# A change to a kernel

A Trainium2 kernel in raw Bass. Each change is traced through the code before it is run; then its result is given, and at the end why.

## The inputs

From the reference program:

~~~python
kernel_name = 'mk_sandwich_d1_jaxref_r4_44d4f3'
~~~

The reference program's inputs, by name, type and shape:

~~~text
L0_attn_hidden_states: float32 [2, 1024, 512]
L0_attn_Wq: float32 [512, 512]
L0_attn_bq: float32 [512]
L0_attn_Wk: float32 [512, 512]
L0_attn_bk: float32 [512]
L0_attn_Wv: float32 [512, 512]
L0_attn_bv: float32 [512]
L0_ffn_Wg: float32 [512, 8]
L0_ffn_W1: float32 [8, 512, 704]
L0_ffn_W3: float32 [8, 512, 704]
L0_ffn_W2: float32 [8, 704, 512]
L0_ffn_sw1: float32 [512, 704]
L0_ffn_sw3: float32 [512, 704]
L0_ffn_sw2: float32 [704, 512]
~~~

## The kernel

This version passes the check below. Parts that the changes do not touch are left out, as marked.

~~~python
from contextlib import ExitStack
import concourse.bass as bass
from concourse import mybir
ALU = mybir.AluOpType
ACT = mybir.ActivationFunctionType
AXX = mybir.AxisListType.X
F32 = mybir.dt.float32
F32R = mybir.dt.float32r
BF16 = mybir.dt.bfloat16
U32 = mybir.dt.uint32
P = 128
T = 2048
SEQ = 1024
D = 512
HEADS = 16
HD = 32
NB = 8
E = 8
H = 704
CAP = 256
TOP = 62
EPS = 1e-5
# ... lines 23 to 28 stand in the diff
class Slot:
    def __init__(self, sem):
        self.sem, self.count = sem, 0
    def next(self):
        self.count += 16
        return Mark(self.sem, self.count)
class Ring:
    def __init__(self, bufs, slots=None, first=()):
        self.bufs, self.n = bufs, -1
        self.busy = [list(first) for _ in bufs]
        self.slots = slots
    def take(self):
        self.n += 1
        i = self.n % len(self.bufs)
        free, self.busy[i] = self.busy[i], []
        return i, self.bufs[i], free
class Queues:
    def __init__(self, sems):
        self.q = {e: [] for e in ("pe", "dve", "act", "pool", "sp")}
        self.sem = sems
        self.count = {e: 0 for e in sems}
    def do(self, e, fn, after=(), mark=True):
        inc = None
        out = None
        if mark:
            self.count[e] += 1
            inc = (self.sem[e], 1)
            out = Mark(self.sem[e], self.count[e])
        self.q[e].append((tuple(after), fn, inc))
        return out
    def dma(self, e, slot, fn, after=()):
        m = slot.next()
        self.q[e].append((tuple(after), fn, (slot.sem, 16)))
        return m
    def emit(self, e, eng):
        reached = {}
        for after, fn, inc in self.q[e]:
            need = {}
            for m in after:
                if m is not None and m.count > need.get(id(m.sem), (0, None))[0]:
# ... lines 69 to 74 left out
            if inc is not None:
                ins.then_inc(inc[0], inc[1])
def sandwich(nc, x, wq, bq, wk, bk, wv, bv, wg, w1, w3, w2, s1, s3, s2, out):
    xf = x.rearrange("b t d -> (b t) d")
# ... lines 79 to 85 stand in the diff
    shd = nc.dram_tensor("scr_sh", (T, D), F32, kind="Internal").ap()
    xdd = nc.dram_tensor("scr_xd", (E * CAP, D), F32, kind="Internal").ap()
    h2d = nc.dram_tensor("scr_h2", (T // 2, D), F32, kind="Internal").ap()
    oed = nc.dram_tensor("scr_oe", (E * CAP, D), F32, kind="Internal").ap()
    qrows = qtok.rearrange("t (h d) -> (t h) d", d=HD)
    crows = ctxd.rearrange("t (h d) -> (t h) d", d=HD)
    with ExitStack() as top:
        sems = {e: top.enter_context(nc.semaphore(f"s_{e}")) for e in ("pe", "dve", "act", "pool")}
        Q = Queues(sems)
        do, dma = Q.do, Q.dma
        names = iter(range(1000))
        def slot():
# ... lines 98 to 105 stand in the diff
            if e == "act":
                return do(e, lambda g: g.activation(dst, src, ACT.Copy), after)
            return do(e, lambda g: g.tensor_copy(dst, src), after)
        def tt(dst, a, b, op, after, e="dve"):
            return do(e, lambda g: g.tensor_tensor(dst, a, b, op), after)
        def ts(dst, a, s1_, s2_, op0, op1, after, e="dve"):
            if op1 is None:
                return do(e, lambda g: g.tensor_scalar(dst, a, s1_, None, op0), after)
            return do(e, lambda g: g.tensor_scalar(dst, a, s1_, s2_, op0, op1), after)
        def act(dst, src, fn, after, **kw):
            return do("act", lambda g: g.activation(dst, src, fn, **kw), after)
        def red(dst, src, op, after):
            return do("dve", lambda g: g.tensor_reduce(dst, src, AXX, op), after)
        def mm(ps, a, b, start, stop, after=(), mark=False):
            return do("pe", lambda g: g.matmul(ps, a, b, start=start, stop=stop, skip_group_check=True),
                      after, mark=mark)
        def tr(ps, a, idn, after=(), mark=False):
            return do("pe", lambda g: g.transpose(ps, a, idn), after, mark=mark)
        def split(hi, lo, src, e_hi, after):
            a = copy(e_hi, hi, src, after)
# ... lines 126 to 132 stand in the diff
        wghl = sb(top, "wghl", [P, 4, 2, E], F32R)
        wt8 = sb(top, "wt8", [P, E])
        e256 = sb(top, "e256", [P, E])
        mhalf = sb(top, "mhalf", [P, 1])
        FG = sb(top, "FG", [P, 16], U32)
        GK = sb(top, "GK", [P, 16])
        GC = sb(top, "GC", [P, 16, HD])
# ... lines 140 to 144 left out
        STC = Ring([sb(top, f"STC{i}", [P, 16]) for i in range(4)])
        early = ExitStack()
        tri = sb(early, "tri", [P, P])
        sel = sb(early, "sel", [P, 4, 16])
        bqk = sb(early, "bqk", [P, 2, 4])
# ... lines 150 to 158 stand in the diff
        k0 = do("pool", lambda g: g.memset(mhalf[:, :], -0.5))
        m_half = k0
# ... lines 161 to 168 stand in the diff
        k0 = do("pool", lambda g: g.affine_select(out=sel[:, :, :], in_=sel[:, :, :], compare_op=ALU.is_ge, fill=0.0,
                                                  base=0, pattern=[[128, 4], [-32, 16]], channel_multiplier=1), [k0])
        m_sel = do("pool", lambda g: g.affine_select(out=sel[:, :, :], in_=sel[:, :, :], compare_op=ALU.is_ge,
                                                     fill=0.0, base=31, pattern=[[-128, 4], [32, 16]],
                                                     channel_multiplier=-1), [k0])
        for i in range(E):
            do("pool", lambda g, i=i: g.memset(wt8[:, i:i + 1], float(E - i)))
            m_e = do("pool", lambda g, i=i: g.memset(e256[:, i:i + 1], float(CAP * i)))
        m_cst = m_e
        NRM = [sb(early, f"NRM{b}", [16, SEQ]) for b in range(2)]
        TV = [sb(early, f"TV{b}", [16, 64]) for b in range(2)]
        TI = [sb(early, f"TI{b}", [16, 64], U32) for b in range(2)]
        IDF = [sb(early, f"IDF{b}", [16, 64]) for b in range(2)]
        FD = [sb(early, f"FD{b}", [16, 2, 64]) for b in range(2)]
        FS = [sb(early, f"FS{b}", [16, 2, 64]) for b in range(2)]
# ... lines 184 to 191 stand in the diff
        def load_bias():
            dma("sp", cs, lambda g: g.dma_start(bqk[:, 0, :], bq.rearrange("(c p) -> p c", p=P),
                                                allow_slow_non_contiguous=True))
            dma("sp", cs, lambda g: g.dma_start(bqk[:, 1, :], bk.rearrange("(c p) -> p c", p=P),
# ... lines 196 to 203 left out
        def product3(ps, lh, ll, rh, rl, start, stop, after=(), mark=False):
# ... lines 205 to 208 left out
        fence = []
# ... lines 210 to 232 left out
        QS = Ring(QS0, [slot() for _ in QS0])
        KS = Ring(KS0, [slot() for _ in KS0])
        VS = Ring(VS0, [slot() for _ in VS0])
        m_ig = {}
        gs_slots = [slot() for _ in range(4)]
        gm, m_gt = [], {}
# ... lines 239 to 245 left out
        heads, vq = {}, {}
        def load_head(n, after=()):
# ... lines 248 to 251 left out
            ki, kb, kfree = KS.take()
            for part, l in enumerate((0, 1, 1)):
                mq = dma("sp", QS.slots[qi], lambda g, part=part, l=l: g.dma_start(
                    f(qb[32 * part:32 * part + 32, :]), qd[l, rows, toks]), qfree + list(after))
            for part, l in enumerate((0, 1, 0)):
                mk = dma("sp", KS.slots[ki], lambda g, part=part, l=l: g.dma_start(
                    f(kb[32 * part:32 * part + 32, :]), kd[l, rows, toks]), kfree + list(after))
            heads[n] = dict(qi=qi, q=qb, ki=ki, k=kb, mq=mq, mk=mk)
        def load_v(m, after=()):
            b, q4 = divmod(m, 4)
# ... lines 262 to 279 stand in the diff
            zt = r2[:, 4, :]
            WH = sb(st, "WH", [P, 4, 3 * D], F32R)
            WL = sb(st, "WL", [P, 4, 3 * D], F32R)
            wraw = Ring([rb[:, :, i * D:(i + 1) * D] for i in range(2)], [slot(), slot()])
            stt = Ring([sb(st, f"stt{i}", [P, 16]) for i in range(4)])
            hn = Ring([CXB[1], CXB[2], sb(st, "hn", [P, D])])
# ... lines 286 to 291 stand in the diff
            pj = Ring(banks[0:4])
            tp = Ring([banks[4], banks[5]])
            ps_n = wide[:, 0:512]
            qtp = Ring([wide[:, 512:1024]])
            xload = []
            def load_x(t):
                i, b, free = xr.take()
# ... lines 299 to 364 left out
            def proj_group(g4):
# ... lines 366 to 443 left out
                for j in range(4):
                    pi, pb, pfree = pj.take()
                    for k in range(4):
                        m_p = product3(pb[:, :], HTb[:, 0, k, j * P:(j + 1) * P], HTb[:, 1, k, j * P:(j + 1) * P],
                                       WH[:, k, 2 * D:3 * D], WL[:, k, 2 * D:3 * D], k == 0, k == 3,
# ... lines 449 to 467 stand in the diff
            def topk_round(b, r):
                N_, V_, I_ = NRM[b], TV[b], TI[b]
                prev = [tk[b]["m"]] if r else list(m_nrm[2 * b:2 * b + 2])
                v8 = V_[:, 8 * r:8 * r + 8]
                i8 = I_[:, 8 * r:8 * r + 8]
                a = do("dve", lambda g: g.max(v8, N_[:, :]), prev)
                b_ = do("dve", lambda g: g.max_index(i8, v8, N_[:, :]), [a])
                if r < 7:
                    b_ = do("dve", lambda g: g.match_replace(N_[:, :], v8, N_[:, :], -1.0), [a, b_])
                tk[b]["m"] = b_
# ... lines 478 to 542 left out
        def h_x1(t):
# ... lines 544 to 549 left out
            m_s = dma("sp", x1_slots[t % 4], lambda g: g.dma_start(x1d[t * P:(t + 1) * P, :], xb[:, :]),
# ... lines 551 to 554 left out
        def h_mean2(t):
            d = hs[t]
            d["m_r"] = norm_scale(loads[t][4][:, :], d["sb"], [d["m_x1"]])
        with ExitStack() as st:
# ... lines 559 to 592 stand in the diff
                a2 = copy("dve", GS[:, :, 64:96], G[:, r, :], [])
                a3 = tt(GS[:, :, 0:32], G[:, r, :], f(GS[:, :, 32:64]), ALU.subtract, [a1])
                wi, wb, wfree = W_.take()
                for k in range(8):
                    m_t = tr(wb[0:96, k * P:(k + 1) * P], f(GS[:, k, :]), ident[:, :],
                             [a2, a3] + wfree + begun, mark=(k == 7))
                gs_busy[:] = [m_t]
                m_gt[b] = copy("act", GT[:, r, :].rearrange("p r (z t) -> p r z t", z=3)[:, :, 0:3:2, :],
                               wb[0:96, :].rearrange("p (r z t) -> p r z t", r=8, z=2), [m_t] + begun)
# ... lines 602 to 845 stand in the diff
                for i in (2 * m, 2 * m + 1):
                    b, g = divmod(i, 8)
                    sc.append(dma("pool", sc_slots[i % 2], lambda e, b=b, g=g, i=i: e.indirect_dma_start(
                        out=crows, out_offset=bass.IndirectOffsetOnAxis(ap=ISC[:, b, g:g + 1], axis=0),
                        in_=GC[:, i, :], in_offset=None,
                        bounds_check=T * HEADS - 1, oob_is_err=False),
# ... lines 852 to 904 stand in the diff
        early.close()
        with ExitStack() as st:
            XT = Ring([sb(st, f"XT{i}", [P, 2, 4, 512], F32R) for i in range(2)])
            XL = Ring([sb(st, f"XL{i}", [P, 4, P]) for i in range(2)])
# ... lines 909 to 914 left out
            HH = sb(st, "HH", [P, 2, 6, 512], F32R)
            h2s = [slot() for _ in range(2)]
            SIL = Ring([sb(st, f"SIL{i}", [P, 512]) for i in range(2)], first=fence_ct)
# ... lines 918 to 993 left out
                def take(t, di, ps, m_p):
                    oi, ob, of = OUTR.take()
                    m_o = copy("act", ob[:, :], ps, [m_p] + of)
                    DN.busy[di].append(m_o)
                    dst = dst_of(t)
                    m_st = dma("sp", OUTR.slots[oi], lambda g: g.dma_start(dst, ob[:, :]), [m_o])
                    OUTR.busy[oi].append(m_st)
                    marks.append(m_st)
# ... lines 1002 to 1279 left out
                    def take(t, di, ps, m_p):
                        k_(t, di, ps, m_p)
                        if q == 0:
                            work()
# ... lines 1284 to 1290 left out
                    def take(t, di, ps, m_p):
                        combine(4 * g + t, ps, [m_p], lambda a: DN.busy[di].append(a))
                        if t % 2 == 1:
                            conclude(4 * g + t - 1)
                            conclude(4 * g + t)
                        if t < 2:
                            fetch(4 * g + t + 2, False)
# ... lines 1298 to 1317 left out
def Q_last(Q, e):
    return Mark(Q.sem[e], Q.count[e])
# ... lines 1320 to 1333 left out
    for i, (shape, dtype) in enumerate(_OUTS):
# ... lines 1335 to 1340 left out
~~~

## The check

Each version is built for the chip and then run in the instruction-level simulator with its race detector on. The run must end, and the outputs must be finite and agree with the reference within bounds. A version can fail by a data race, a semaphore race, a deadlock, NaN or inf, wrong values, a read of memory that it has not written, or a refusal by the build. The simulator fills memory that was never written with NaN and refuses most reads of bytes that still belong to an earlier tile. The race detector takes semaphore waits and drains, with what follows from them, as order. Queue order serves between TensorE's matmuls and transposes, except in the row-tile case below; on another engine it does not order a compute instruction's write after an earlier compute instruction's read, whatever the distance. It also counts as data races, when nothing orders them, two engines on one PSUM bank and 32-partition quadrant, reads included; two matmuls from different row tiles of one tiling mode into one bank and quadrant; and two Pool instructions in which different Q7 cores both read or both write the same 16 partitions, the cores being counted from each operand's start partition. A wait on an engine's compute instruction covers its earlier compute instructions. Most reads of SBUF or PSUM bytes last written under another tensor's name are refused, padding included.

## Change 1, to the kernel above

~~~diff
--- before.py
+++ after.py
@@ -23,6 +23,7 @@
 SCALE = HD ** -0.5
 FAR = 4096.0
 FAR_ROW = 1048576.0
+VW = HD + 2
 class Mark:
     def __init__(self, sem, count):
         self.sem, self.count = sem, count
@@ -79,7 +80,7 @@
     outf = out.rearrange("b t d -> (b t) d")
     qd = nc.dram_tensor("scr_q", (2, D, T), F32, kind="Internal").ap()
     kd = nc.dram_tensor("scr_k", (2, D, T), F32, kind="Internal").ap()
-    vd = nc.dram_tensor("scr_v", (T, 2 * D), F32, kind="Internal").ap()
+    vd = nc.dram_tensor("scr_v", (T, HEADS * VW), F32, kind="Internal").ap()
     qtok = nc.dram_tensor("scr_qtok", (T, D), F32, kind="Internal").ap()
     ctxd = nc.dram_tensor("scr_ctx", (T, D), F32, kind="Internal").ap()
     x1d = nc.dram_tensor("scr_x1", (T, D), F32, kind="Internal").ap()
@@ -98,8 +99,10 @@
             return Slot(top.enter_context(nc.semaphore(f"d{next(names)}")))
         def sb(stack, name, shape, dt=F32):
             return stack.enter_context(nc.sbuf_tensor(name, shape, dt))
-        banks = [top.enter_context(nc.psum_tensor(f"bank{i}", [P, 512], F32)) for i in range(6)]
+        banks = [top.enter_context(nc.psum_tensor(f"bank{i}", [P, 512], F32)) for i in range(4)]
         wide = top.enter_context(nc.psum_tensor("wide", [P, 1024], F32))
+        wide2 = top.enter_context(nc.psum_tensor("wide2", [P, 1024], F32))
+        banks += [wide2[:, 0:512], wide2[:, 512:1024]]
         def f(ap):
             return ap.bitcast(F32)
         def copy(e, dst, src, after):
@@ -126,7 +129,6 @@
             b = tt(lo, src, f(hi), ALU.subtract, list(after) + [a])
             return [a, b]
         ident = sb(top, "ident", [P, P])
-        swap = sb(top, "swap", [P, P])
         trib = sb(top, "trib", [P, P], BF16)
         onesb = sb(top, "onesb", [P, P], BF16)
         wgs = sb(top, "wgs", [P, 4, E])
@@ -150,9 +152,9 @@
         bvb = sb(early, "bvb", [P, D])
         IG = sb(early, "IG", [P, 2, 8], U32)
         G = sb(early, "G", [P, 16, HD])
-        QS0 = [sb(early, f"QSe{i}", [96, SEQ], F32R) for i in range(2)]
-        KS0 = [sb(early, f"KSe{i}", [96, SEQ], F32R) for i in range(2)]
-        VS0 = [sb(early, "VSe", [P, 9, 2, 192], F32R)]
+        QS0 = [sb(early, f"QSe{i}", [97, SEQ], F32R) for i in range(2)]
+        KS0 = [sb(early, f"KSe{i}", [97, SEQ], F32R) for i in range(2)]
+        VS0 = [sb(early, "VSe", [P, 9, 4 * VW])]
         k0 = do("pool", lambda g: g.memset(ident[:, :], 0.0))
         m_id = do("pool", lambda g: g.affine_select(out=ident[:, :], in_=ident[:, :], compare_op=ALU.not_equal,
                                                     fill=1.0, base=0, pattern=[[-1, P]], channel_multiplier=1), [k0])
@@ -161,8 +163,6 @@
         k0 = do("pool", lambda g: g.memset(tri[:, :], 1.0))
         k0 = do("pool", lambda g: g.affine_select(out=tri[:, :], in_=tri[:, :], compare_op=ALU.is_ge,
                                                   fill=0.0, base=0, pattern=[[1, P]], channel_multiplier=-1), [k0])
-        do("pool", lambda g: g.tensor_copy(swap[:, 0:64], ident[:, 64:128]), [m_id])
-        m_swap = do("pool", lambda g: g.tensor_copy(swap[:, 64:128], ident[:, 0:64]), [m_id])
         m_tri = do("pool", lambda g: g.tensor_copy(trib[:, :], tri[:, :]), [k0])
         m_ones = do("pool", lambda g: g.memset(onesb[:, :], 1.0))
         k0 = do("pool", lambda g: g.memset(sel[:, :, :], 1.0))
@@ -184,8 +184,18 @@
         EQ = [sb(early, f"EQ{b}", [16, 2, 64]) for b in range(2)]
         RC = sb(early, "RC", [16, 2])
         zs = slot()
+        m_krow, k0 = [], m_cst
+        for b in KS0:
+            k0 = do("pool", lambda g, b=b: g.memset(f(b[96:97, :]), -1.0), [k0])
+            m_krow.append(k0)
+        m_vzero = []
+        for b in VS0:
+            do("pool", lambda g, b=b: g.memset(b[64:128, 0, :], 0.0), [k0])
+            k0 = do("pool", lambda g, b=b: g.memset(b[0:64, 8, :], 0.0), [k0])
+            m_vzero.append(k0)
+        m_kfirst = k0
         m_rc = do("pool", lambda g: g.iota(RC[:, :], [[SEQ * HEADS, 2]], base=0, channel_multiplier=1,
-                                           allow_small_or_imprecise_dtypes=True))
+                                           allow_small_or_imprecise_dtypes=True), [m_kfirst])
         cs = slot()
         m_bias = Mark(cs.sem, 64)
         m_wg = []
@@ -262,18 +272,12 @@
             vi, vb, vfree = VS.take()
             t0 = b * SEQ
             fr = vfree + list(after)
+            cols = slice(q4 * 4 * VW, (q4 + 1) * 4 * VW)
             s = VS.slots[vi]
-            def part(r, j, rows):
-                for a in range(2):
-                    v = f(vb[0:r, j, a, 64:192])
-                    w_ = vd[t0 + rows.start:t0 + rows.stop, q4 * 256 + a * 128:q4 * 256 + a * 128 + 128]
-                    if r == 128:
-                        w_ = w_.rearrange("(j p) c -> p j c", p=P)
-                    m = dma("sp", s, lambda g, v=v, w_=w_: g.dma_start(v, w_), fr)
-                return m
-            part(64, 0, slice(0, 64))
-            part(128, slice(1, 8), slice(64, 960))
-            mv = part(64, 8, slice(960, 1024))
+            dma("sp", s, lambda g: g.dma_start(vb[0:64, 0, :], vd[t0:t0 + 64, cols]), fr)
+            dma("sp", s, lambda g: g.dma_start(
+                vb[:, 1:8, :], vd[t0 + 64:t0 + 960, cols].rearrange("(j p) c -> p j c", p=P)), fr)
+            mv = dma("sp", s, lambda g: g.dma_start(vb[64:128, 8, :], vd[t0 + 960:t0 + SEQ, cols]), fr)
             vq[m] = dict(i=vi, v=vb, m=mv)
         with ExitStack() as st:
             xr = Ring([r2[:, i, :] for i in range(4)], [slot() for _ in range(4)])
@@ -286,6 +290,9 @@
             HT = Ring([sb(st, f"HT{i}", [P, 2, 4, 512], F32R) for i in range(2)])
             q32 = Ring(XXB[0:4])
             kv32 = Ring([XXB[4], CXB[0]])
+            vtr = Ring([sb(st, f"vt{i}", [P, HEADS, VW]) for i in range(2)], [slot(), slot()])
+            for b in vtr.bufs:
+                m_vone = do("pool", lambda g, b=b: g.memset(b[:, :, HD:VW], 1.0))
             hl = Ring([sb(st, f"hl{i}", [P, 2, 512], F32R) for i in range(4)], [slot() for _ in range(4)])
             sqr = Ring([sb(st, f"sq{i}", [P, 512]) for i in range(2)])
             qtr = Ring([sb(st, f"qt{i}", [P, 512]) for i in range(2)], [slot(), slot()])
@@ -449,19 +456,15 @@
                                        pfree + ready + m_w[2, 3], mark=(k == 3))
                     while late:
                         late.pop(0)()
-                    i32, vb, vfree = kv32.take()
-                    m_v = tt(vb[:, :], pb[:, :], bvb[:, :], ALU.add, [m_p, m_bias] + vfree)
+                    vi, vb, vfree = vtr.take()
+                    m_v = tt(vb[:, :, 0:HD], pb[:, :].rearrange("p (h d) -> p h d", d=HD),
+                             bvb[:, :].rearrange("p (h d) -> p h d", d=HD), ALU.add, [m_p, m_bias] + vfree)
                     pj.busy[pi].append(m_v)
                     topk_step(12 * g4 + 8 + j)
-                    li, lb, lfree = hl.take()
-                    l4 = lb[:, :, :].rearrange("p a b -> p (a b)").rearrange("p (h l d) -> p h l d", l=2, d=HD)
-                    s = split(l4[:, :, 0, :], l4[:, :, 1, :], vb[:, :].rearrange("p (h d) -> p h d", d=HD), "act",
-                              [m_v] + lfree)
-                    kv32.busy[i32] += s
                     dst = vd[tok + j * P:tok + (j + 1) * P, :]
-                    m_s = dma("sp", hl.slots[li], lambda g, dst=dst, lb=lb: g.dma_start(
-                        dst, f(lb[:, :, :]).rearrange("p l t -> p (l t)")), s)
-                    hl.busy[li].append(m_s)
+                    m_s = dma("sp", vtr.slots[vi], lambda g, dst=dst, vb=vb: g.dma_start(
+                        dst, vb[:, :, :].rearrange("p h d -> p (h d)")), [m_v, m_vone])
+                    vtr.busy[vi].append(m_s)
                     vstore.append(m_s)
                 HT.busy[hti].append(m_p)
             tk = [{} for _ in range(2)]
@@ -559,34 +562,35 @@
             def ring(name, n, shape, dt=F32, slots=False, first=fence_ps):
                 return Ring([sb(st, f"{name}{i}", shape, dt) for i in range(n)],
                             [slot() for _ in range(n)] if slots else None, first=first)
-            for r, shape in ((QS, [96, SEQ]), (KS, [96, SEQ]), (VS, [P, 9, 2, 192])):
-                for i in range(len(r.bufs), 2 if r is VS else 4):
-                    r.bufs.append(sb(st, f"late{next(names)}", shape, F32R))
+            for r, shape, n, dt in ((QS, [97, SEQ], 6, F32R), (KS, [97, SEQ], 6, F32R), (VS, [P, 9, 4 * VW], 2, F32)):
+                for i in range(len(r.bufs), n):
+                    r.bufs.append(sb(st, f"late{next(names)}", shape, dt))
                     r.busy.append(list(fence))
                     r.slots.append(slot())
-            PT = ring("PT", 4, [P, 2, 6, P], F32R)
-            PTG = ring("PTG", 3, [P, 2, 512], F32R)
-            PP = ring("PP", 4, [P, 2, 256])
-            ST = ring("ST", 6, [P, 4, 2, 2])
-            OS = ring("OS", 2, [P, 256])
-            OT = ring("OT", 2, [P, 4, HD])
+            row_slots = [slot() for _ in QS.bufs]
+            PT = ring("PT", 4, [P, 512])
+            PTG = ring("PTG", 3, [P, 512])
+            MX = ring("MX", 4, [P, NB])
+            MR = ring("MR", 4, [NB, P], F32R)
+            RS = ring("RS", 2, [P, NB])
             PG = ring("PG", 1, [P, SEQ], first=fence)
             SG = ring("SG", 2, [P, 4], first=fence)
             GS = sb(st, "GS", [P, 8, 96], F32R)
             GT = sb(st, "GT", [96, 16, 192], F32R)
-            CT = ring("CT", 8, [P, 2, P], slots=True, first=fence)
-            S_ = Ring(banks[0:2], first=fence_ps)
-            T_ = Ring(banks[2:4], first=fence_ps)
-            O_ = Ring(banks[4:6], first=fence_ps)
-            W_ = Ring([wide], first=fence_ps)
+            CT = ring("CT", 2, [P, NB, P], slots=True, first=fence)
+            W_ = Ring([wide, wide2], first=fence_ps)
+            ST_ = Ring(banks[0:2], first=fence_ps)
+            O_ = Ring(banks[2:4], first=fence_ps)
             begun = fence
-            for b in PT.bufs:
-                m_z = do("pool", lambda g, b=b: g.memset(f(b[:, :, 1, :]), 0.0), fence_ps)
-                m_z = do("pool", lambda g, b=b: g.memset(f(b[:, :, 4, :]), 0.0), fence_ps)
-            for b in VS.bufs:
-                m_z = do("pool", lambda g, b=b: g.memset(f(b[:, :, :, 0:64]), 0.0), begun)
-            m_zpt = m_z
-            m_zgt = do("pool", lambda g: g.memset(f(GT[:, :, 64:128]), 0.0), fence)
+            m_krows = {i: m for i, m in enumerate(m_krow)}
+            for i in range(len(m_krow), len(KS.bufs)):
+                m_k = do("pool", lambda g, b=KS.bufs[i]: g.memset(f(b[96:97, :]), -1.0), begun + [Q_last(Q, "pool")])
+                m_krows[i] = m_k
+            for b in VS.bufs[len(m_vzero):]:
+                do("pool", lambda g, b=b: g.memset(b[64:128, 0, :], 0.0), [m_k])
+                m_k = do("pool", lambda g, b=b: g.memset(b[0:64, 8, :], 0.0), [m_k])
+                m_vzero.append(m_k)
+            m_zgt = do("pool", lambda g: g.memset(f(GT[:, :, 64:128]), 0.0), fence + [m_k])
             def stack_q(b):
                 r = slice(8 * b, 8 * b + 8)
                 a1 = copy("dve", GS[:, :, 32:64], G[:, r, :], gm[8 * b + 4:8 * b + 8] + begun + gs_busy)
@@ -602,244 +606,160 @@
                 W_.busy[wi].append(m_gt[b])
             gs_busy = []
             ct, ctx_stored, gp = {}, {}, {}
-            pairs = {}
-            def no(self):
-                pass
-            class Local:
-                def __init__(self, i, p, s):
-                    self.i, self.p, self.s = i, p, s
-                    self.n = 2 * i + s
-                def scores(self):
-                    n, p, s = self.n, self.p, self.s
-                    hd = heads[n]
-                    self.si, sbk, sfree = S_.take()
-                    if s == 0:
-                        sti, stb, stfree = ST.take()
-                        pairs[self.i, p] = dict(sti=sti, st=stb, stfree=stfree)
-                    self.g = pairs[self.i, p]
-                    stb, stfree = self.g["st"], self.g["stfree"]
-                    for a in range(2):
-                        i = 2 * p + a
-                        lo, hi = max(0, 128 * i - 64), min(SEQ, 128 * i + 192)
-                        c0 = a * 256 + (64 if i == 0 else 0)
-                        m_s = mm(sbk[:, c0:c0 + hi - lo], hd["q"][:, i * P:(i + 1) * P], hd["k"][:, lo:hi],
-                                 True, True, [hd["mq"], hd["mk"]] + sfree, mark=(a == 1))
-                    self.v = sbk[:, :].rearrange("p (a c) -> p a c", a=2)
-                    self.rng = [(64, 256) if p == 0 and a == 0 else (0, 192) if p == 3 and a == 1 else (0, 256)
-                                for a in range(2)]
-                    if p in (0, 3):
-                        for a in range(2):
-                            l, r = self.rng[a]
-                            m_x = red(stb[:, 0, a, s:s + 1], self.v[:, a, l:r], ALU.max, [m_s] + stfree)
-                    else:
-                        m_x = red(stb[:, 0, :, s], self.v, ALU.max, [m_s] + stfree)
-                    self.m_b = ts(stb[:, 1, :, s], stb[:, 0, :, s], -SCALE, None, ALU.mult, None, [m_x])
-                    if p == 3:
-                        QS.busy[hd["qi"]].append(m_s)
-                        KS.busy[hd["ki"]].append(m_s)
-                def exps(self):
-                    stb = self.g["st"]
-                    s = self.s
-                    self.pi, self.P, pfree = PP.take()
-                    for a in range(2):
-                        l, r = self.rng[a]
-                        self.m_e = act(self.P[:, a, l:r], self.v[:, a, l:r], ACT.Exp, [self.m_b] + pfree,
-                                       bias=stb[:, 1, a, s:s + 1], scale=SCALE, accum_out=stb[:, 2, a, s:s + 1])
-                    S_.busy[self.si].append(self.m_e)
-                def turn(self):
-                    p = self.p
-                    self.ti, tb, tfree = T_.take()
-                    self.pti, self.pt, ptfree = PT.take()
-                    self.rows = []
-                    for a in range(2):
-                        for half in range(2):
-                            l = half * 128
-                            r = l + 128
-                            if p == 0 and a == 0 and half == 0:
-                                l = 64
-                            if p == 3 and a == 1 and half == 1:
-                                r = 192
-                            k = 2 * a + half
-                            self.rows.append(r - l)
-                            m_t = tr(tb[0:r - l, k * P:(k + 1) * P], self.P[:, a, l:r], ident[:, :],
-                                     [self.m_e] + tfree, mark=(k == 3))
-                    PP.busy[self.pi].append(m_t)
-                    if p == 0:
-                        parts = [(64, 0, 1), (128, 1, 3), (128, 3, 4)]
-                    elif p == 3:
-                        parts = [(128, 0, 1), (128, 1, 3), (64, 3, 4)]
-                    else:
-                        parts = [(128, 0, 4)]
-                    self.parts = []
-                    for rows, k0, k1 in parts:
-                        src = tb[0:rows, k0 * P:k1 * P]
-                        dst = []
-                        for l in range(2):
-                            if k1 - k0 == 4:
-                                d = self.pt[0:rows, l, :, :].rearrange("p (a h) q -> p a h q", a=2)[:, :, 0:3:2, :]
-                            else:
-                                n = (0, 2, 3, 5)[k0]
-                                d = self.pt[0:rows, l, n:n + k1 - k0, :]
-                            dst.append(d)
-                        src = src.rearrange("p (a h q) -> p a h q", a=2, h=2) if k1 - k0 == 4 \
-                            else src.rearrange("p (k q) -> p k q", q=P)
-                        self.parts.append((src, dst[0], dst[1]))
-                    self.m_hi = turn_hi(self.parts, [m_t, m_zpt] + ptfree)
-                def rest(self):
-                    m_lo = turn_lo(self.parts, self.m_hi)
-                    T_.busy[self.ti].append(m_lo)
-                    self.m_pt = [self.m_hi, m_lo]
-                def values(self):
-                    n, p, s, g_ = self.n, self.p, self.s, self.g
-                    V = vq[n // 4]
-                    j = n % 4
-                    if s == 0:
-                        g_["oi"], g_["o"], g_["ofree"] = O_.take()
-                    ob = g_["o"]
-                    for t in (1, 0, 2):
-                        rows = self.rows[(0, 1, 3)[t]]
-                        for l in range(2):
-                            first = t == 1 and l == 0
-                            c0 = 128 * s
-                            c1 = c0 + 128 - 64 * s - 32 * l
-                            w = V["v"][0:rows, 2 * p + t, j // 2, c0:c1]
-                            m_o = mm(ob[0:c1 - c0, 0:256], w,
-                                     self.pt[0:rows, l, 2 * t:2 * t + 2, :], first and s == 0,
-                                     s == 1 and t == 2 and l == 1,
-                                     self.m_pt + [V["m"], m_zpt] + g_["ofree"], mark=(t == 2 and l == 1))
-                    PT.busy[self.pti].append(m_o)
-                    if s == 0:
-                        return
-                    self.oi, self.os, fr = OS.take()
-                    self.m_c = copy("act", self.os[:, :], ob[:, 0:256], [m_o] + fr)
-                def finish(self):
-                    if self.s == 0:
-                        return
-                    i, p, g_ = self.i, self.p, self.g
-                    stb, ob = g_["st"], g_["o"]
-                    for a in range(2):
-                        m_t = tr(ob[:, 256 + a * P:256 + (a + 1) * P], self.os[:, a * P:(a + 1) * P], swap[:, :],
-                                 [self.m_c, m_swap], mark=(a == 1))
-                    OS.busy[self.oi].append(m_t)
-                    m_r = do("dve", lambda g: g.reciprocal(stb[:, 3, :, :], stb[:, 2, :, :]), [self.m_e])
-                    oi, ot, otfree = OT.take()
-                    m_a = red(ot[:, :, :], ob[:, 256:512].rearrange("p (k v d) -> p k d v", v=2, d=HD), ALU.add,
-                              [m_t] + otfree)
-                    O_.busy[g_["oi"]].append(m_a)
-                    b, i8 = divmod(i, 8)
-                    if i % 2 == 0:
-                        ct[p] = CT.take()
-                    ci, cb, cfree = ct[p]
-                    c0 = 64 * (i % 2)
-                    m_f = tt(cb[:, :, c0:c0 + 64].rearrange("p a (s d) -> p a s d", s=2),
-                             ot[:, :, :].rearrange("p (a s) d -> p a s d", a=2),
-                             stb[:, 3, :, :].unsqueeze(3).broadcast_to([P, 2, 2, HD]), ALU.mult,
-                             [m_a, m_r] + cfree, e="pool")
-                    OT.busy[oi].append(m_f)
-                    ST.busy[g_["sti"]].append(m_f)
-                    if i % 2 == 1:
-                        r0 = b * SEQ + 256 * p
-                        h0 = (i8 // 2) * P
-                        m = dma("sp", CT.slots[ci], lambda g: g.dma_start(
-                            ctxd[r0:r0 + 256, h0:h0 + P].rearrange("(a p) c -> p a c", p=P), cb[:, :, :]), [m_f])
-                        CT.busy[ci].append(m)
-                        ctx_stored.setdefault(i // 2, []).append(m)
-            def turn_hi(parts, after):
-                for src, hi, lo in parts:
-                    a = copy("act", hi, src, after)
-                return a
-            def turn_lo(parts, m_hi):
-                for src, hi, lo in parts:
-                    b = tt(lo, src, f(hi), ALU.subtract, [m_hi])
-                return b
-            class GlobalScores:
-                def __init__(self, i):
-                    self.i = i
-                def scores(self):
-                    i = self.i
-                    self.wi, wb, wfree = W_.take()
-                    self.wb = wb
-                    pgi, pg, pgfree = PG.take()
-                    sgi, sg, sgfree = SG.take()
-                    gp[i] = dict(pgi=pgi, pg=pg, free=pgfree + sgfree, sgi=sgi, sg=sg)
-                    for c in range(2):
-                        for s in range(2):
-                            hd = heads[2 * i + s]
-                            m_s = mm(wb[:, c * 512:(c + 1) * 512], GT[:, i, 64 * s:64 * s + 128],
-                                     hd["k"][:, c * 512:(c + 1) * 512], s == 0, s == 1,
-                                     [hd["mk"], m_gt[i // 8], m_zgt] + wfree, mark=(c == 1))
-                            if c == 1:
-                                KS.busy[hd["ki"]].append(m_s)
-                    m_x = red(sg[:, 0:1], wb[:, :], ALU.max, [m_s] + gp[i]["free"])
-                    self.m_b = ts(sg[:, 1:2], sg[:, 0:1], -SCALE, None, ALU.mult, None, [m_x])
-                def exps(self):
-                    g_ = gp[self.i]
-                    sg = g_["sg"]
-                    g_["m_e"] = act(g_["pg"][:, :], self.wb[:, :], ACT.Exp, [self.m_b] + g_["free"],
-                                    bias=sg[:, 1:2], scale=SCALE, accum_out=sg[:, 2:3])
-                    W_.busy[self.wi].append(g_["m_e"])
-                turn = rest = values = finish = no
-            class GlobalValues:
-                def __init__(self, i, r):
-                    self.i, self.r = i, r
-                    self.tiles = [[0, 1, 2, 3], [4, 5, 6, 7], [8]][r]
-                scores = exps = no
-                def turn(self):
-                    g_ = gp[self.i]
-                    self.ti, tb, tfree = T_.take()
-                    self.pti, self.pt, ptfree = PTG.take()
-                    for k, t in enumerate(self.tiles):
-                        lo, hi = max(0, 128 * t - 64), min(SEQ, 128 * t + 64)
-                        m_t = tr(tb[0:hi - lo, k * P:(k + 1) * P], g_["pg"][:, lo:hi], ident[:, :],
-                                 [g_["m_e"]] + tfree, mark=(t == self.tiles[-1]))
-                    self.parts = [(tb[0:rows, l:r], self.pt[0:rows, 0, l:r], self.pt[0:rows, 1, l:r])
-                                  for rows, l, r in ([(64, 0, 128), (128, 128, 512)], [(128, 0, 512)],
-                                                     [(64, 0, 128)])[self.r]]
-                    if self.r == 2:
-                        PG.busy[g_["pgi"]].append(m_t)
-                    self.m_hi = turn_hi(self.parts, [m_t] + ptfree)
-                rest = Local.rest
-                def values(self):
-                    i, r = self.i, self.r
-                    g_ = gp[i]
-                    V = vq[i // 2]
-                    ofree = []
-                    if r == 0:
-                        g_["wi"], g_["w"], ofree = W_.take()
-                    w = g_["w"]
-                    for k, t in enumerate(self.tiles):
-                        rows = 64 if t in (0, 8) else 128
-                        m_o = mm(w[:, 0:256].rearrange("p (l q) -> p l q", l=2), V["v"][0:rows, t, i % 2, 64:192],
-                                 self.pt[0:rows, :, k * P:(k + 1) * P], t == 0, t == 8,
-                                 self.m_pt + [V["m"]] + ofree, mark=(k == len(self.tiles) - 1))
-                    PTG.busy[self.pti].append(m_o)
-                    if r < 2:
-                        return
-                    if i % 2 == 1:
-                        VS.busy[V["i"]].append(m_o)
-                    self.oi, self.os, fr = OS.take()
-                    os = self.os
-                    m_c = copy("act", os[:, 0:128], w[:, 128:256], [m_o] + fr)
-                    self.m_a = tt(os[:, 128:256], w[:, 0:128], os[:, 0:128], ALU.add, [m_c])
-                def finish(self):
-                    if self.r < 2:
-                        return
-                    i = self.i
-                    g_ = gp[i]
-                    w, sg = g_["w"], g_["sg"]
-                    m_t = tr(w[:, 512:640], self.os[:, 128:256], ident[:, :], [self.m_a], mark=True)
-                    OS.busy[self.oi].append(m_t)
-                    m_r = do("dve", lambda g: g.reciprocal(sg[:, 3:4], sg[:, 2:3]), [g_["m_e"]])
+            def row_max(n, u):
+                hd = heads[n]
+                wi, wb, wfree = W_.take()
+                if u == 0:
+                    hd["mi"], hd["mx"], hd["mfree"] = MX.take()
+                mx, mfree = hd["mx"], hd["mfree"]
+                for a in range(4):
+                    i = 4 * u + a
+                    lo, hi = max(0, 128 * i - 64), min(SEQ, 128 * i + 192)
+                    c0 = a * 256 + (64 if i == 0 else 0)
+                    m_s = mm(wb[:, c0:c0 + hi - lo], hd["q"][0:96, i * P:(i + 1) * P], hd["k"][0:96, lo:hi],
+                             True, True, [hd["mq"], hd["mk"]] + wfree, mark=(a == 3))
+                if u == 0:
+                    a1 = red(mx[:, 0:1], wb[:, 64:256], ALU.max, [m_s] + mfree)
+                    a2 = red(mx[:, 1:4], wb[:, 256:1024].rearrange("p (a c) -> p a c", a=3), ALU.max, [m_s])
+                else:
+                    a1 = red(mx[:, 4:7], wb[:, 0:768].rearrange("p (a c) -> p a c", a=3), ALU.max, [m_s])
+                    a2 = red(mx[:, 7:8], wb[:, 768:960], ALU.max, [m_s])
+                W_.busy[wi].append(a2)
+                hd["m_mx"] = a2
+            def row_shift(n):
+                hd = heads[n]
+                ti, tb, tfree = ST_.take()
+                m_t = tr(tb[0:NB, 0:P], hd["mx"][:, :], ident[:, :], [hd["m_mx"]] + tfree, mark=True)
+                MX.busy[hd["mi"]].append(m_t)
+                ri, rw, rfree = MR.take()
+                m_c = copy("act", rw[:, :], tb[0:NB, 0:P], [m_t] + rfree)
+                ST_.busy[ti].append(m_c)
+                qb = hd["q"]
+                hd["m_row"] = dma("sp", Rows[hd["qi"]], lambda g: g.dma_start(
+                    f(qb[96:97, :]).rearrange("o (b q) -> o b q", q=P), f(rw[:, :])), [m_c])
+                MR.busy[ri].append(hd["m_row"])
+            Rows = row_slots
+            def local_scores(n, c):
+                hd = heads[n]
+                si, sbk, sfree = ST_.take()
+                q, k = hd["q"], hd["k"]
+                after = [hd["mq"], hd["mk"], hd["m_row"], m_krows[hd["ki"]]] + sfree
+                if c < 3:
+                    parts = [(2 * c + 1, 0, 256), (2 * c + 2, 256, 512)]
+                else:
+                    parts = [(7, 0, 256), (0, 256, 384), (8, 384, 512)]
+                for t, c0, c1 in parts:
+                    k0 = 0 if t == 0 else SEQ - P if t == 8 else 128 * t - 64
+                    q0 = 0 if t == 0 else 128 * (t - 1)
+                    m_s = mm(sbk[:, c0:c1], k[0:97, k0:k0 + P], q[0:97, q0:q0 + c1 - c0], True, True, after,
+                             mark=(c1 == 512))
+                if c == 3:
+                    QS.busy[hd["qi"]].append(m_s)
+                    KS.busy[hd["ki"]].append(m_s)
+                pi, pt, pfree = PT.take()
+                m_e = act(pt[:, :], sbk[:, :], ACT.Exp, [m_s] + pfree, scale=SCALE)
+                ST_.busy[si].append(m_e)
+                hd["pt", c] = (pi, pt, m_e)
+            def local_values(n, c):
+                hd = heads[n]
+                V = vq[n // 4]
+                v0 = (n % 4) * VW
+                pi, pt, m_e = hd["pt", c]
+                if c == 0:
+                    hd["oi"], hd["o"], hd["ofree"] = O_.take()
+                ob = hd["o"]
+                after = [m_e, V["m"], m_vzero[V["i"]]] + hd["ofree"]
+                pairs = [(2 * c, 2 * c + 1), (2 * c + 1, 2 * c + 1), (2 * c + 1, 2 * c + 2), (2 * c + 2, 2 * c + 2)]
+                if c == 3:
+                    pairs = [(6, 7), (7, 7), (0, 0), (7, 8)]
+                for k, (i, t) in enumerate(pairs):
+                    m_o = mm(ob[:, i * VW:i * VW + HD + 1], pt[:, k * P:(k + 1) * P], V["v"][:, t, v0:v0 + HD + 1],
+                             c == 0 and k == 0, k == 3, after, mark=(k == 3))
+                PT.busy[pi].append(m_o)
+                if c == 3:
+                    hd["m_o"] = m_o
+            def local_finish(n):
+                hd = heads[n]
+                m, j = divmod(n, 4)
+                ob = hd["o"][:, 0:NB * VW].rearrange("p (a c) -> p a c", c=VW)
+                if j == 0:
+                    ct[m] = CT.take()
+                ci, cb, cfree = ct[m]
+                ri, rs, rfree = RS.take()
+                m_r = do("dve", lambda g: g.reciprocal(rs[:, :], ob[:, :, HD]), [hd["m_o"]] + rfree)
+                m_f = tt(cb[:, :, j * HD:(j + 1) * HD], ob[:, :, 0:HD],
+                         rs[:, :].unsqueeze(2).broadcast_to([P, NB, HD]), ALU.mult, [m_r] + cfree)
+                RS.busy[ri].append(m_f)
+                O_.busy[hd["oi"]].append(m_f)
+                if j == 3:
+                    b, q4 = divmod(m, 4)
+                    mk = dma("sp", CT.slots[ci], lambda g: g.dma_start(
+                        ctxd[b * SEQ:(b + 1) * SEQ, q4 * P:(q4 + 1) * P].rearrange("(a p) c -> p a c", p=P),
+                        cb[:, :, :]), [m_f])
+                    CT.busy[ci].append(mk)
+                    ctx_stored[m] = [mk]
+            def global_scores(i):
+                wi, wb, wfree = W_.take()
+                pgi, pg, pgfree = PG.take()
+                sgi, sg, sgfree = SG.take()
+                g_ = gp[i] = dict(pgi=pgi, pg=pg, sgi=sgi, sg=sg)
+                for c in range(2):
                     for s in range(2):
-                        rw = slice(64 * s, 64 * s + 64)
-                        m_a = red(GC[rw, i, :], w[rw, 512 + 64 * s:576 + 64 * s].rearrange("p (v d) -> p d v", v=2),
-                                  ALU.add, [m_t])
-                    W_.busy[g_["wi"]].append(m_a)
-                    m_f = ts(GC[:, i, :], GC[:, i, :], sg[:, 3:4], None, ALU.mult, None, [m_a, m_r])
-                    SG.busy[g_["sgi"]].append(m_f)
-                    g_["m_f"] = m_f
-                    if i % 2 == 1 and i > 1:
-                        scatter_rows(i // 2 - 1)
+                        hd = heads[2 * i + s]
+                        m_s = mm(wb[:, c * 512:(c + 1) * 512], GT[:, i, 64 * s:64 * s + 128],
+                                 hd["k"][0:96, c * 512:(c + 1) * 512], s == 0, s == 1,
+                                 [hd["mk"], m_gt[i // 8], m_zgt] + wfree, mark=(c == 1))
+                        if c == 1:
+                            KS.busy[hd["ki"]].append(m_s)
+                m_x = red(sg[:, 0:1], wb[:, :], ALU.max, [m_s] + sgfree)
+                m_b = ts(sg[:, 1:2], sg[:, 0:1], -SCALE, None, ALU.mult, None, [m_x])
+                g_["wi"], g_["w"], g_["m_b"], g_["pgfree"] = wi, wb, m_b, pgfree
+            def global_exp(i):
+                g_ = gp[i]
+                g_["m_e"] = act(g_["pg"][:, :], g_["w"][:, :], ACT.Exp, [g_["m_b"]] + g_["pgfree"],
+                                bias=g_["sg"][:, 1:2], scale=SCALE)
+                W_.busy[g_["wi"]].append(g_["m_e"])
+            TILES = ([0, 1, 2, 3], [4, 5, 6, 7], [8])
+            def global_turn(i, r):
+                g_ = gp[i]
+                ti, tb, tfree = ST_.take()
+                pi, pt, pfree = PTG.take()
+                n = len(TILES[r])
+                for k, t in enumerate(TILES[r]):
+                    k0 = 0 if t == 0 else SEQ - P if t == 8 else 128 * t - 64
+                    m_t = tr(tb[:, k * P:(k + 1) * P], g_["pg"][:, k0:k0 + P], ident[:, :],
+                             [g_["m_e"]] + tfree, mark=(k == n - 1))
+                if r == 2:
+                    PG.busy[g_["pgi"]].append(m_t)
+                m_c = copy("act", pt[:, 0:n * P], tb[:, 0:n * P], [m_t] + pfree)
+                ST_.busy[ti].append(m_c)
+                g_["pt", r] = (pi, pt, m_c)
+            def global_values(i, r):
+                g_ = gp[i]
+                V = vq[i // 2]
+                v0 = (i % 2) * 2 * VW
+                pi, pt, m_c = g_["pt", r]
+                w = heads[2 * i + 1]["o"][:, NB * VW:NB * VW + 2 * VW]
+                for k, t in enumerate(TILES[r]):
+                    m_o = mm(w, pt[:, k * P:(k + 1) * P], V["v"][:, t, v0:v0 + 2 * VW], False, t == 8,
+                             [m_c, V["m"]], mark=(k == len(TILES[r]) - 1))
+                PTG.busy[pi].append(m_o)
+                g_["m_o"] = m_o
+                if r == 2 and i % 2 == 1:
+                    VS.busy[V["i"]].append(m_o)
+            def global_finish(i):
+                g_ = gp[i]
+                sg = g_["sg"]
+                w = heads[2 * i + 1]["o"][:, NB * VW:NB * VW + 2 * VW]
+                for s in range(2):
+                    rw = slice(64 * s, 64 * s + 64)
+                    c0 = s * VW
+                    m_r = do("dve", lambda g, rw=rw, c0=c0: g.reciprocal(sg[rw, 2:3], w[rw, c0 + HD:c0 + HD + 1]),
+                             [g_["m_o"]])
+                    m_f = ts(GC[rw, i, :], w[rw, c0:c0 + HD], sg[rw, 2:3], None, ALU.mult, None, [m_r])
+                SG.busy[g_["sgi"]].append(m_f)
+                O_.busy[heads[2 * i + 1]["oi"]].append(m_f)
+                g_["m_f"] = m_f
             sc_slots = [slot() for _ in range(2)]
             sc = []
             def scatter_rows(m):
@@ -852,53 +772,66 @@
                         ctx_stored[m] + [gp[i]["m_f"], m_ig[b]] + ([sc[i - 2]] if i >= 2 else [])))
                 if m % 4 == 3:
                     ctx_ready[m // 4] = sc[-2:]
-            units, hook = [], {}
-            for i in range(16):
-                hook[len(units)] = i
-                local = [Local(i, p, s) for p in range(4) for s in range(2)]
-                wide_ = [GlobalScores(i)] + [GlobalValues(i, r) for r in range(3)]
-                units += local[0:5] + [wide_[0], local[5], wide_[1], wide_[2], local[6], wide_[3], local[7]]
-            U = len(units)
             def rows_1():
                 wi, wb, wfree = W_.take()
                 W_.busy[wi].append(topk_rows(1, wb, wfree))
                 gather_q(1, begun)
-            chores = {4: lambda: stack_q(0), 28: rows_1, 52: lambda: stack_q(1)}
+            chores = {22: rows_1, 44: lambda: stack_q(1)}
+            for r in range(3, 8):
+                chores[4 * r - 9] = lambda r=r: topk_round(1, r)
             for b in busy13 + busy2:
                 b += begun
-            for u in range(U + 7):
-                if u == 136:
+            load_head(2)
+            load_head(3)
+            for n in range(2):
+                row_max(n, 0)
+                row_max(n, 1)
+                row_shift(n)
+            stack_q(0)
+            def slot_of(g):
+                i, k = divmod(g, 8)
+                if i < 16:
+                    if k == 0 and i < 14:
+                        load_head(2 * i + 4)
+                        load_head(2 * i + 5)
+                    if k == 2 and i % 2 == 0 and i < 14:
+                        load_v(i // 2 + 1)
+                    if k == 7 and 2 <= i < 8:
+                        (load_13 if i < 5 else load_2)(0, (i - 2) % 3)
+                    local_scores(g // 4, k % 4)
+                    if k in (0, 1, 3, 4) and i < 15:
+                        n, u = divmod((0, 1, None, 2, 3)[k], 2)
+                        row_max(2 * i + 2 + n, u)
+                    if k == 2:
+                        global_scores(i)
+                    if k in (3, 6) and i < 15:
+                        row_shift(2 * i + 2 + k // 6)
+                    if k >= 5:
+                        global_turn(i, k - 5)
+                if 0 <= g - 1 < 128:
+                    local_values((g - 1) // 4, (g - 1) % 4)
+                if k >= 6 and i < 16:
+                    global_values(i, k - 6)
+                if k == 0 and i > 0:
+                    global_values(i - 1, 2)
+                if k == 2 and i < 16:
+                    global_exp(i)
+                if k % 4 == 0 and g > 0:
+                    local_finish(g // 4 - 1)
+                if k == 0 and i > 0:
+                    global_finish(i - 1)
+                if k == 2 and i % 2 == 0 and i > 0 and i < 16:
+                    scatter_rows(i // 2 - 1)
+                if g == 76:
                     load_tile(0)
                     load_tile(1)
-                if u < U:
-                    if u in hook:
-                        i = hook[u]
-                        if i < 15:
-                            load_head(2 * i + 2)
-                            load_head(2 * i + 3)
-                    if u % 12 == 10 and 30 < u < 100:
-                        n = u // 12 - 2
-                        (load_13 if n < 3 else load_2)(0, n % 3)
-                    if u % 12 == 6 and (u // 12) % 2 == 0 and u // 24 + 1 < 8:
-                        load_v(u // 24 + 1)
-                    units[u].scores()
-                if u % 4 == 2 and 6 <= u < 26:
-                    topk_round(1, 3 + (u - 6) // 4)
-                if 0 <= u - 5 < U:
-                    units[u - 5].values()
-                if 0 <= u - 6 < U:
-                    units[u - 6].finish()
-                if 0 <= u - 1 < U:
-                    units[u - 1].exps()
-                if 0 <= u - 2 < U:
-                    units[u - 2].turn()
-                if 0 <= u - 3 < U:
-                    units[u - 3].rest()
-                if u >= 140 and u % 4 == 0 and (u - 140) // 4 < 12:
-                    t, what = divmod((u - 140) // 4, 3)
+                if g >= 78 and g % 4 == 0 and (g - 80) // 4 < 12:
+                    t, what = divmod((g - 80) // 4, 3)
                     (h_mean, h_x1, h_mean2)[what](t)
-                if u in chores:
-                    chores[u]()
+                if g in chores:
+                    chores[g]()
+            for g in range(129):
+                slot_of(g)
             scatter_rows(7)
             fence = [gp[15]["m_f"], Q_last(Q, "pe"), Q_last(Q, "act"), Q_last(Q, "dve"), Q_last(Q, "pool")]
             fence_ct = ctx_stored[7]
~~~

### Trace

1. Hunks in order.
- `VW = HD + 2` = 34.
- `vd` becomes (T, 16·34 = 544).
- PSUM: four `banks`, `wide`, new `wide2`; `banks[4]`, `banks[5]` become views of `wide2`.
- `swap` and its two Pool copies are removed.
- `QS0`/`KS0` get 97 partitions; `VS0` becomes plain F32 [P, 9, 136].
- New early Pool memsets: `KS0` row 96 = -1.0 through `f(...)`, zeros in `VS0` half tiles; `m_rc` waits on `m_kfirst`.
- `load_v`: three DMAs, tile 8 now lands on partitions 64:128.
- New ring `vtr` [P, 16, 34], Pool memset of columns 32:34 to 1.0, `m_vone`.
- V projection writes `vtr`; the store waits `[m_v, m_vone]`.
- Attention rings: QS and KS grow to 6, new `row_slots`, `MX`, `MR` (F32R), `RS`; `W_` = [wide, wide2], `ST_` = banks 0-1, `O_` = banks 2-3; late memsets.
- Attention body rewritten: `row_max`, `row_shift`, `local_*`, `global_*`.
- New schedule `slot_of(g)`, g = 0..128.

2. PSUM space: 4 + 2 + 2 = 8 banks of 8. `O_` use: 8·34 + 68 = 340 ≤ 512 columns. SBUF per partition: QS and KS go from 8 to 12 buffers of 4 KiB (+16 KiB); VS falls from 2·13,824 to 2·4,896 bytes; PT from 4·6,144 to 4·2,048; PTG from 12,288 to 6,144; PP (8 KiB) goes; CT stays at 8 KiB. The attention phase shrinks. The projection phase adds 4,352 bytes for `vtr` and loses 8,928 in `VSe`.

3. Pool cores and the early memsets. Cores count from each operand's start partition. `memset(f(b[96:97, :]))` is core 0 writing partition 96, in the group 96-111; consecutive ones are chained by `[k0]`, the first on `m_cst`. Then for `VS0[0]`:
`do("pool", ... memset(b[64:128, 0, :], 0.0), [k0])`
`k0 = do("pool", ... memset(b[0:64, 8, :], 0.0), [k0])`
The second waits only on the KS mark, not on the first. The first writes partitions 64-127 with cores 0-3, the second partitions 0-63 with cores 0-3: disjoint groups, no pair. `m_rc` (partitions 0-15) waits on `m_kfirst`, which covers earlier Pool work. Does a later full-width Pool write meet the 64:128 memset? The `vtr` memsets carry no `after`, but they follow `m_rc` in the Pool queue, whose wait on `m_kfirst` is passed before they issue. `m_rc` against the `vtr` memset: core 0 on partitions 0-15 both times. Closed by `[m_kfirst]`.

4. Late memsets. Each KS row memset waits `Q_last(Q, "pool")`; the VS pair waits `[m_k]`; `m_zgt` waits the final `m_k`, which covers the 64:128 memset. Pool DMAs (gathers, scatters) sit in the same queue; their surroundings are left out. `m_vzero[i]` is the second memset's mark and covers the first.

5. `vtr`. `m_vone` is the last memset's mark and covers both buffers. DVE writes columns 0:32, Pool 32:34: disjoint bytes. The store reads all 544 columns after both marks. The memset has no wait on an earlier owner, but `vtr` is allocated in the first phase stack, so none is visible.

6. Head ring. Loads of heads 0, 1 and V 0 stand in left-out lines. Heads 2, 3 take buffers 2, 3; g=0 loads 4, 5 into 4, 5; g=8 (i=1) loads heads 6, 7 into buffers 0, 1, whose busy marks were appended at g=2 (`global_scores`), g=3 and g=7. At i=13 heads 30, 31 reuse buffers 0, 1 of heads 24, 25 (i=12, done). Row 96 of Q is rewritten by the `m_row` DMA after `m_c`, which follows `tr`, which follows on PE the old head's `local_scores`; the transpose's mark covers them. `row_slots[qi]` has one DMA in flight at a time.

7. `W_` rotation. Prologue takes: wide, wide2, wide, wide2, then `stack_q(0)` wide. Per i: k=0, 1 `row_max`, k=2 `global_scores`, k=3, 4 `row_max`. The global buffer is released by `global_exp` in the same slot k=2, before the take at k=4. `rows_1` (g=22) and `stack_q(1)` (g=44) append their marks at once. `m_gt[1]` is first needed at i=8, g=66. In `row_max` i=0 writes columns 64:256 and i=7 writes 768:960, exactly what `red` reads. Each matmul stays inside one bank; `start=True` clears bits only.

8. `ST_` banks. Every taker is PE then ACT, released at once by `m_e` or `m_c`. Values of g-1 run after scores of g; PT has 4 buffers and one pending. PTG: turns at k=5, 6, 7, values at k=6, 7, 0, three buffers, released before the next k=5. `global_values` does not name `m_vzero`, but follows on PE a `local_values` that waited for it.

9. `O_` accumulation. Head n: `start` only at c=0, k=0, clearing the bank's bits on all quadrants. Block 0 gets tile 1 (overwrite) then tile 0 (add); block 7 gets tiles 7, 8; block 1 gets tiles 1, 2, keys 64:320, matching `lo, hi`. Tile 0 uses keys 0:128 with V rows 64:128 zero including the ones column; tile 8 mirrors it. Global values of pair i go to head 2i+1's bank, started at g=8i+5, first written at k=6 with bits clear. At k=0 the last local and global matmuls issue, then `local_finish` waits `hd["m_o"]`, a mark earlier than `global_values(i-1, 2)`.

10. That order matters. At g=8: `local_values(1, 3)` sets `hd["m_o"]`; `global_values(0, 2)` then queues one matmul into `w` = columns 272:340 of the same bank; `local_finish(1)` issues `reciprocal(rs, ob[:, :, HD])` after `[hd["m_o"]] + rfree` only. Does anything order this DVE read after the global matmul? Earlier DVE waits at g=8 are `row_max(4, 0)`'s `m_s`, issued on PE before both. `rfree` is empty for RS buffer 1. The global matmul waits only `[m_c, V["m"]]`, ACT and DMA marks. So a TensorE write and a VectorE read share bank 3 on all four quadrants with no order. The Trainium skill, PSUM — Partial Sum Buffer, states that disjoint columns of one bank and quadrant still collide. The check counts this as a data race. It recurs for every odd head, g = 8, 16, …, 128. `global_finish` waits `g_["m_o"]`, but comes after both reads.

11. Operand legality. Matmuls with K=97 in F32R, plain F32 matmuls of 33 and 68 columns at 4-byte offsets, and an F32R row written by memset and DMA through a bitcast: the Trainium skill does not say whether the build accepts these. The `m_row` DMA writes one partition with a free-dim split, source on 8 partitions; dim 0 alone gives partitions on both sides. DVE ops take one PSUM tensor input. `memset` at start partition 96 or 64 is quadrant-aligned. Masked keys in tiles 0 and 8 may exceed the row max; an overflow to inf times zero would need a scaled gap near 88, unlikely.

12. Weighing. A build refusal over the F32R or odd-width matmuls is possible but not shown by any printed line. The PE-write against DVE-read on the odd head's `O_` bank is certain on every schedule for a detector that follows waits, first at g=8, before any value is compared. The forecast is a data race.

Verdict before the run: it fails with a data race (chance of passing: 10 in 100).

### Result

The version failed with a data race.

~~~text
PsumBankConflict: PSUM bank conflict (core 0): DVE READ(bank3) and the earlier PE WRITE(bank3) both use PSUM bank 3, partitions 0-31, and nothing orders them: the earlier instruction is PE instruction #845 and engine DVE is only synchronized with PE instructions through #844.
Prior Instruction I-6635 :  PE Matmult wait:S[s_act]>=113 out=[dt.float32@bank3_set+272:[[512, 128], [1, 68]]] in=[dt.float32@VSe_set+1088:[[1224, 128], [1, 68]], dt.float32@PTG2_set:[[512, 128], [1, 128]]] start_tensor_calc=False stop_tensor_calc=True tile_size=(128, 128) tile_position=(0, 0)  update:S[s_pe]++1
Current Instruction I-3614 : DVE Reciprocal wait:S[s_pe]>=136 out=[dt.float32@RS1_set:[[8, 128], [1, 8]]] in=[dt.float32@bank3_set+32:[[512, 128], [34, 8]]]  update:S[s_dve]++1
~~~

## Trying a fix

Step 10 found this fault. The DVE Reciprocal into RS1 is `m_r` of `local_finish(1)`, covered only through PE #844; PE #845 is the 68-column matmul of `global_values(0, 2)` at `bank3_set+272`. Each odd head's `m_r` must wait for that matmul's mark, `gp[n // 2]["m_o"]`.

~~~diff
--- before.py
+++ after.py
@@ -687,5 +687,6 @@
                 ci, cb, cfree = ct[m]
                 ri, rs, rfree = RS.take()
-                m_r = do("dve", lambda g: g.reciprocal(rs[:, :], ob[:, :, HD]), [hd["m_o"]] + rfree)
+                m_last = gp[n // 2]["m_o"] if n % 2 else hd["m_o"]
+                m_r = do("dve", lambda g: g.reciprocal(rs[:, :], ob[:, :, HD]), [m_last] + rfree)
                 m_f = tt(cb[:, :, j * HD:(j + 1) * HD], ob[:, :, 0:HD],
                          rs[:, :].unsqueeze(2).broadcast_to([P, NB, HD]), ALU.mult, [m_r] + cfree)
~~~

For odd n, `global_values(n // 2, 2)` is queued just before `local_finish(n)`, and its mark covers the earlier local matmuls. Even heads use the other bank. That matmul waits only for work queued earlier, so no cycle arises, and no space is added. The remaining risk is a later fault in the new schedule or its unprinted users, hidden by this early stop; the printed rings recount cleanly, so a pass is likelier than not. Chance of passing: 77 in 100.

The patched version passed the check.

The run confirms the added wait under the simulator's race detector; the patched version was not run on a chip. The patch cures the fault. `m_last` replaces `hd["m_o"]` for odd `n`, and the later mark still covers the local matmuls before it. What it gives up is the overlap of that reciprocal with the last global matmul, which shares its bank. Even heads and the packed `O_` layout stay as they were.

## Why change 1 failed

Two engines on one PSUM bank and quadrant need an order, whatever columns they touch. The rule comes from the Trainium skill, PSUM — Partial Sum Buffer, and the message agrees. The earlier kernel kept the global sum in a `W_` buffer, apart from the `O_` banks.

A chip would be harmed too when the two overlap: that page reports `PSUM_COLLISION` and wrong read data (not run here).

The trace in hindsight. Step 10 decided it. Two side claims are false, and neither touches the verdict. Step 10 calls `rfree` empty for RS buffer 1, but `RS = ring("RS", 2, [P, NB])` takes the default `first=fence_ps`, so the first `rfree` is `fence_ps`, which is set before the attention loop and cannot cover PE #845. Step 11 says the masked keys may exceed the row max, but keys 64:128 of tile 0 lie inside block 0's window 0:192 and keys 896:960 of tile 8 lie inside block 7's window 832:1024, so `row_max` already covers them.

The result settles step 11's doubt about the build: the K=97 F32R matmuls, the 33- and 68-column F32 matmuls and the bitcast row were accepted. The patched version keeps them.

Three steps rested on left-out lines: step 4 (Pool gathers), step 5 (earlier owner of `vtr`) and step 6 (first loads of heads 0, 1 and V). The trace named no second fault, and the patched version's run showed none.

To carry over. When a change packs a second accumulation into spare columns of a PSUM bank, check that every VectorE or ScalarE access to that bank is ordered against each matmul, earlier or later in the queue, that writes the same bank on a 32-partition quadrant both touch, and not only against the matmul that wrote the columns being read.
